# A change to a kernel

A Trainium2 kernel in Tile for eight cores. Each change is traced through the code before it is run; then its result is given, and at the end why.

## The inputs

From the reference program:

~~~python
kernel_name = 'mk_vit_tower_postln_d1_tok_img512_r4_b3beee'
~~~

The reference program's inputs, by name, type and shape, before any split over the cores:

~~~text
x: bfloat16 [128, 64, 64, 3]
L0_tok_conv_w: bfloat16 [16, 16, 15, 128]
L0_tok_conv_b: bfloat16 [128]
L0_tok_gamma: bfloat16 [128]
L0_tok_beta: bfloat16 [128]
L0_tok_dense_w: bfloat16 [128, 128]
L0_tok_dense_b: bfloat16 [128]
L0_attn_w_qkv: bfloat16 [384, 128]
L0_attn_w_o: bfloat16 [128, 128]
L0_ffn_Wr: bfloat16 [128, 4]
L0_ffn_br: bfloat16 [4]
L0_ffn_Wgate: bfloat16 [4, 128, 4]
L0_ffn_bgate: bfloat16 [4, 4]
L0_ffn_W1: bfloat16 [16, 128, 512]
L0_ffn_W3: bfloat16 [16, 128, 512]
L0_ffn_W2: bfloat16 [16, 512, 128]
~~~

## The kernel

This version passes the check below.

~~~python
from concourse import mybir
BF = mybir.dt.bfloat16
F16 = mybir.dt.float16
F32 = mybir.dt.float32
I32 = mybir.dt.int32
ALU = mybir.AluOpType
ACT = mybir.ActivationFunctionType
AX = mybir.AxisListType
def _tap(name, ap):
    pass
def input_shard_spec():
    return {"x": (("core_a", "core_b", "hbm"), None, None, None)}
def _compute(tc, ins, mine, sb, ps, done):
    nc = tc.nc
    V, S, G, T = nc.vector, nc.scalar, nc.gpsimd, nc.tensor
    def sbt(shape, dt, name):
        return sb.tile(shape, dt, name=name)
    x = ins["x"]
    cw4 = ins["L0_tok_conv_w"]
    cwh = cw4[:].rearrange("(h i) j s d -> h (i j) (s d)", h=2)
    X = sbt([128, 8 * 192], BF, "X")
    wt = sbt([128, 5, 2, 384], BF, "wt")
    wh = sbt([128, 2, 128], BF, "wh")
    Xr = sbt([128, 192], BF, "Xr")
    Xh = sbt([128, 4, 2, 64], BF, "Xh")
    warm = sbt([128, 128], BF, "warm")
    ident = sbt([128, 128], F32, "ident")
    tiny = sbt([128, 4], F32, "tiny")
    V.memset(ident[:], 1.0)
    V.memset(warm[:], 0.0)
    V.memset(wt[96:128, 3, 1, :], 0.0)
    V.memset(wt[0:32, 4, 0, :], 0.0)
    V.memset(wt[96:128, 1, :, :], 0.0)
    V.memset(wt[0:1, 2, :, :], 0.0)
    V.memset(wh[:], 0.0)
    V.memset(Xr[:], 0.0)
    V.memset(tiny[:], -0.5)
    nhalf = tiny[:, 0:1]
    V.memset(Xh[:], 0.0)
    V.memset(Xh[0:64, :, 0, 48:49], 1.0)
    def wide(n):
        return warm[:].unsqueeze(1).broadcast_to([128, n, 128])
    xh = x[:].rearrange("b (p h i) w c -> h (b p) (i w c)", p=4, h=2)
    xrow = x[:].rearrange("b i w c -> (b i) (w c)")
    def cslice(rows, cols):
        return cwh[:, rows, cols].rearrange("h p f -> p h f")
    nc.sync.dma_start(out=X[0:64, :], in_=xh[0])
    nc.scalar.dma_start(out=X[64:128, :], in_=xh[1])
    nc.sync.dma_start(out=wt[:, 0, :, :], in_=cslice(slice(0, 128), slice(0, 384)))
    nc.scalar.dma_start(out=wt[0:112, 3, :, :], in_=cslice(slice(16, 128), slice(1152, 1536)))
    nc.sync.dma_start(out=wt[16:128, 4, :, :], in_=cslice(slice(0, 112), slice(1536, 1920)))
    nc.scalar.dma_start(out=wt[0:112, 1, :, :], in_=cslice(slice(1, 113), slice(384, 768)))
    nc.sync.dma_start(out=wt[112:128, 3, 0, :], in_=cwh[1, 0:16, 1152:1536])
    nc.sync.dma_start(out=wt[0:16, 4, 1, :], in_=cwh[0, 112:128, 1536:1920])
    nc.sync.dma_start(out=wt[16:128, 2, :, :], in_=cslice(slice(15, 127), slice(768, 1152)))
    nc.sync.dma_start(out=wt[112:127, 1, :, :], in_=cslice(slice(113, 128), slice(384, 768)))
    nc.sync.dma_start(out=wt[1:16, 2, :, :], in_=cslice(slice(0, 15), slice(768, 1152)))
    qkvb = sbt([128, 3, 128], BF, "qkvb")
    nc.sync.dma_start(out=qkvb[:], in_=ins["L0_attn_w_qkv"][:].rearrange("(s o) i -> o s i", s=3))
    dwb = sbt([128, 128], BF, "dwb")
    nc.sync.dma_start(out=dwb[:], in_=ins["L0_tok_dense_w"][:])
    colb = sbt([128, 4], BF, "colb")
    for i, n in enumerate(("L0_tok_gamma", "L0_tok_beta", "L0_tok_dense_b")):
        nc.sync.dma_start(out=colb[:, i:i + 1], in_=ins[n][:].unsqueeze(1))
    wob = sbt([128, 128], BF, "wob")
    nc.sync.dma_start(out=wob[:], in_=ins["L0_attn_w_o"][:])
    wrb = sbt([128, 20], BF, "wrb")
    nc.sync.dma_start(out=wrb[:, 0:4], in_=ins["L0_ffn_Wr"][:])
    nc.sync.dma_start(out=wrb[:, 4:20].rearrange("d (g e) -> d g e", g=4), in_=ins["L0_ffn_Wgate"][:].rearrange("g d e -> d g e"))
    rbb = sbt([128, 20], BF, "rbb")
    nc.sync.dma_start(out=rbb[:, 0:4], in_=ins["L0_ffn_br"][:].unsqueeze(0).broadcast_to([128, 4]))
    nc.sync.dma_start(out=rbb[:, 4:20], in_=ins["L0_ffn_bgate"][:].rearrange("g e -> (g e)").unsqueeze(0).broadcast_to([128, 16]))
    w1 = sbt([128, 16, 512], BF, "w1")
    w3 = sbt([128, 16, 512], BF, "w3")
    w2 = sbt([128, 16, 512], BF, "w2")
    for q in range(4):
        e = slice(4 * q, 4 * q + 4)
        nc.sync.dma_start(out=w1[:, e, :], in_=ins["L0_ffn_W1"][e].rearrange("e p h -> p e h"))
        nc.sync.dma_start(out=w3[:, e, :], in_=ins["L0_ffn_W3"][e].rearrange("e p h -> p e h"))
        nc.sync.dma_start(out=w2[:, e, :], in_=ins["L0_ffn_W2"][e].rearrange("e (p k) d -> p e (k d)", k=4))
    S.activation(tiny[:, 1:2], tiny[:, 0:1], ACT.Exp)
    pi = sbt([128, 3], I32, "pi")
    G.iota(pi[:, 0:1], pattern=[[0, 1]], base=0, channel_multiplier=1)
    G.affine_select(out=ident[:], in_=ident[:], pattern=[[-1, 128]], compare_op=ALU.is_equal, fill=0.0, base=0, channel_multiplier=1)
    hm = sbt([128, 8, 16], F16, "hm")
    G.memset(hm[:], 1.0)
    G.affine_select(out=hm[:], in_=hm[:], pattern=[[-16, 8], [0, 16]], compare_op=ALU.is_ge, fill=0.0, base=0, channel_multiplier=1)
    G.affine_select(out=hm[:], in_=hm[:], pattern=[[16, 8], [0, 16]], compare_op=ALU.is_ge, fill=0.0, base=15, channel_multiplier=-1)
    nc.gpsimd.dma_start(out=Xr[1:64, :], in_=xrow[15:15 + 16 * 63:16, :])
    nc.gpsimd.dma_start(out=Xr[64:127, :], in_=xrow[16:16 + 16 * 63:16, :])
    for h in range(2):
        nc.gpsimd.dma_start(out=wh[64:112, h, :], in_=cw4[15 * h, :, 9 + 3 * h:12 + 3 * h, :])
    for h in range(2):
        nc.gpsimd.dma_start(out=wh[0:24, h, :], in_=cw4[h * 8:h * 8 + 8, 0, 3:6, :])
        nc.gpsimd.dma_start(out=wh[24:48, h, :], in_=cw4[h * 8:h * 8 + 8, 15, 6:9, :])
    nc.gpsimd.dma_start(out=wh[48:49, 0, :], in_=ins["L0_tok_conv_b"][:].unsqueeze(0))
    avg = sbt([128, 128], F32, "avg")
    G.memset(avg[:], 1.0 / 128)
    vx = sbt([128, 2, 2, 4, 96], F16, "vx")
    G.memset(vx[:], 0.0)
    hm32 = sbt([128, 8, 16], F32, "hm32")
    G.tensor_copy(hm32[:], hm[:])
    dq = sbt([128, 16], F32, "dq")
    def cols(ap):
        return ap.rearrange("p g (b r) -> p g b r", b=2)[:, :, :, 0:16]
    def win(ap, h):
        return ap[:, h // 2, 32 * (h % 2):32 * (h % 2) + 32]
    idb = sbt([128, 128], BF, "idb")
    V.tensor_copy(idb[:], ident[:])
    idh = sbt([128, 128], F16, "idh")
    pm = sbt([128, 4], F32, "pm")
    V.tensor_scalar(out=pi[:, 1:2], in0=pi[:, 0:1], scalar1=3, scalar2=None, op0=ALU.bitwise_and)
    V.tensor_scalar(out=pi[:, 2:3], in0=pi[:, 0:1], scalar1=15, scalar2=None, op0=ALU.bitwise_and)
    pf = sbt([128, 2], F32, "pf")
    V.tensor_copy(pf[:], pi[:, 1:3])
    V.tensor_scalar(out=pm[:, 0:1], in0=pf[:, 0:1], scalar1=0.5, scalar2=None, op0=ALU.is_gt)
    V.tensor_scalar(out=pm[:, 1:2], in0=pf[:, 0:1], scalar1=2.5, scalar2=None, op0=ALU.is_lt)
    V.tensor_scalar(out=pm[:, 2:3], in0=pf[:, 1:2], scalar1=14.5, scalar2=None, op0=ALU.is_lt)
    V.tensor_scalar(out=pm[:, 3:4], in0=pf[:, 1:2], scalar1=0.5, scalar2=None, op0=ALU.is_gt)
    wps = ps.tile([128, 512], F32, name="wps", tag="a")
    for _ in range(7):
        T.matmul(wps[:], warm[:], wide(4), start=True, stop=True)
    X4 = X[:].rearrange("p (i w c) -> p i w c", i=8, w=64)
    Xp = sbt([128, 4, 3, 128], BF, "Xp")
    for c in (0, 1, 2):
        dst = Xp[:, :, c, :].rearrange("p x (i j) -> p i x j", i=8)
        src = X4[:, :, :, c].rearrange("p i (x j) -> p i x j", x=4)
        (S.copy if c == 2 else V.tensor_copy)(dst, src)
    xT = sbt([128, 4, 2, 256], BF, "xT")
    def flip(c, bank, eng):
        xp = ps.tile([128, 4, 2, 64], BF, name="xp", tag=bank)
        for px in range(4):
            src = Xp[:, px, c, :] if c < 3 else Xh[:, px].rearrange("p a k -> p (a k)")
            T.transpose(xp[:, px].rearrange("k h b -> k (h b)"), src, idb[:])
        dst = xT[:, c].rearrange("k h (b x) -> k x h b", x=4)
        (V.tensor_copy if eng is V else S.copy)(dst, xp[:])
    flip(0, "e", V)
    flip(1, "f", S)
    flip(2, "g", V)
    V.tensor_copy(Xh[:, 1:4, 0, 0:24].rearrange("p x (i c) -> p x i c", c=3), X4[:, :, 15:63:16, :].rearrange("p i w c -> p w i c"))
    V.tensor_copy(Xh[:, 0:3, 0, 24:48].rearrange("p x (i c) -> p x i c", c=3), X4[:, :, 16:64:16, :].rearrange("p i w c -> p w i c"))
    for r in range(2):
        pr = slice(64 * r, 64 * r + 64)
        V.tensor_scalar(
            out=Xh[pr, :, 1, 0:48], in0=Xr[pr, :].rearrange("p (x k) -> p x k", x=4),
            scalar1=pm[pr, r:r + 1], scalar2=None, op0=ALU.mult)
    for s in (1, 2):
        V.tensor_scalar(out=wt[:, s], in0=wt[:, s], scalar1=pm[:, s + 1:s + 2], scalar2=None, op0=ALU.mult)
    V.tensor_copy(idh[:], ident[:])
    order = [(s, kt) for s in (0, 3, 4, 1, 2) for kt in range(6)]
    ys_ = [ps.tile([128, 128], F32, name="y", tag="ah"[t]) for t in range(2)]
    def conv():
        for n, (s, kt) in enumerate(order):
            if n % 6 == 0:
                for t in range(2):
                    for (s_, k_) in order[n:n + 6]:
                        T.matmul(ys_[t][:], xT[:, k_ // 2, k_ % 2, t * 128:t * 128 + 128], wt[:, s_, k_ % 2, (k_ // 2) * 128:(k_ // 2) * 128 + 128], start=(n == 0 and k_ == 0), stop=False)
                if n == 6:
                    flip(3, "e", S)
                    setup0()
        for t in range(2):
            for h in range(2):
                T.matmul(ys_[t][:], xT[:, 3, h, t * 128:t * 128 + 128], wh[:, h, :], start=False, stop=(h == 1))
        yield 0.15
        setup1()
        fill(4)
    col = sbt([128, 4], F32, "col")
    dw = sbt([128, 128], F32, "dw")
    voT = sbt([128, 2, 128], F32, "voT")
    wqm = sbt([128, 8, 128], BF, "wqm")
    A = sbt([128, 8, 128], BF, "A")
    wr = sbt([128, 20], F32, "wr")
    rb = sbt([128, 20], F32, "rb")
    wrc = sbt([128, 20], F32, "wrc")
    big = sbt([128, 2, 128], F32, "big")
    hmf = sbt([128, 8], F32, "hmf")
    def setup0():
        V.tensor_copy(hmf[:], hm[:, :, 0])
        V.tensor_reduce(out=dq[:], in_=ident[:].rearrange("p (h q) -> p q h", h=8), axis=AX.X, op=ALU.add)
        for h in range(8):
            if h % 2:
                S.activation(wqm[:, h, :], qkvb[:, 0, :], ACT.Copy, scale=hmf[:, h:h + 1])
            else:
                V.tensor_scalar(out=wqm[:, h, :], in0=qkvb[:, 0, :], scalar1=hmf[:, h:h + 1], scalar2=None, op0=ALU.mult)
        S.copy(dw[:], dwb[:])
        S.copy(col[:, 0:3], colb[:, 0:3])
    def setup1():
        for g in range(2):
            ap_ = ps.tile([128, 4, 128], F32, name="ap_", tag="eg"[g])
            for h in range(4):
                T.matmul(ap_[:, h, :], wqm[:, 4 * g + h, :], qkvb[:, 1, :], start=True, stop=True)
            S.copy(A[:, 4 * g:4 * g + 4, :], ap_[:])
        wtp = ps.tile([128, 2, 128], BF, name="wtp", tag="e")
        T.transpose(wtp[:, 0, :], qkvb[:, 2, :], idb[:])
        T.transpose(wtp[:, 1, :], wob[:], idb[:])
        S.copy(voT[:], wtp[:])
    def setup2():
        S.copy(wr[:], wrb[:])
        S.copy(rb[:], rbb[:])
        wmp = ps.tile([128, 20], F32, name="wmp", tag="h")
        T.matmul(wmp[:], avg[:], wr[:], start=True, stop=True)
        V.tensor_tensor(out=wrc[:], in0=wr[:], in1=wmp[:], op=ALU.subtract)
    def fill(n):
        idle = ps.tile([128, 512], F32, name="idle", tag="f")
        for _ in range(n):
            T.matmul(idle[:, 0:256], warm[:], wide(2), start=True, stop=True)
    def rstd(dst, mvt, eps):
        vv = sb.tile([128, 1], F32, name="vv", bufs=4)
        V.tensor_scalar(out=vv[:], in0=mvt[:, 1:2], scalar1=eps, scalar2=None, op0=ALU.add)
        G.tensor_tensor(out=dst, in0=vv[:], in1=nhalf, op=ALU.pow)
    h2h = sbt([128, 2, 128], F16, "h2h")
    h2T = sbt([128, 256], F16, "h2T")
    tw = sbt([128, 2, 16], F32, "tw")
    routed = set()
    begun = []
    def chain(t):
        def w(shape, name, dt=F32):
            return sb.tile([128] + shape, dt, name=name, bufs=2)
        banks = dict(zip(
            ("yp", "hp", "zp0", "zp1", "vp", "sc", "ptp", "rr", "rq", "cx", "lp", "h2p"),
            ("c", "b", "d", "c", "b", "d", "c", "b", "a", "c", "d", "c") if t == 0 else
            ("g", "h", "h", "g", "e", "h", "g", "f", "e", "g", "e", "g")))
        def pst(name, shape, dt=F32):
            return ps.tile([128] + shape, dt, name=name, tag=banks[name])
        ts = slice(t * 128, (t + 1) * 128)
        y = ys_[t]
        def stats(mvt, src):
            st = w([6], "st")
            V.bn_stats(out=st[:], in_=src)
            yield 0.25
            V.bn_aggr(out=mvt, in_=st[:])
            yield 0.2
        mv = w([2], "mv")
        rs = w([1], "rs")
        yield from stats(mv[:], y[:])
        rstd(rs[:], mv, 1e-3)
        yield 0.95
        yn = w([128], "yn")
        if t == 0:
            V.tensor_scalar(out=yn[:], in0=y[:], scalar1=mv[:, 0:1], scalar2=rs[:], op0=ALU.subtract, op1=ALU.mult)
        else:
            nb = w([1], "nb")
            V.scalar_tensor_tensor(out=nb[:], in0=mv[:, 0:1], scalar=-1.0, in1=rs[:], op0=ALU.mult, op1=ALU.mult)
            S.activation(yn[:], y[:], ACT.Identity, scale=rs[:], bias=nb[:])
        _tap("yn%d" % t, yn[:])
        yield 0.5
        yp = pst("yp", [128])
        T.transpose(yp[:], yn[:], ident[:])
        if t == 1:
            fill(2)
        yield 0.3
        yT = w([128], "yT")
        if t == 0:
            V.tensor_scalar(out=yT[:], in0=yp[:], scalar1=col[:, 0:1], scalar2=col[:, 1:2], op0=ALU.mult, op1=ALU.add)
        else:
            S.activation(yT[:], yp[:], ACT.Identity, scale=col[:, 0:1], bias=col[:, 1:2])
        yield 0.5
        hp = pst("hp", [128])
        T.matmul(hp[:], dw[:], yT[:], start=True, stop=True)
        yield 0.4
        hT = w([128], "hT")
        hTb = w([128], "hTb", BF)
        if t == 0:
            V.tensor_scalar(out=hTb[:], in0=hp[:], scalar1=col[:, 2:3], scalar2=None, op0=ALU.add)
            S.activation(hT[:], hp[:], ACT.Identity, bias=col[:, 2:3], scale=1.0)
        else:
            S.activation(hTb[:], hp[:], ACT.Identity, bias=col[:, 2:3], scale=1.0)
            V.tensor_scalar(out=hT[:], in0=hp[:], scalar1=col[:, 2:3], scalar2=None, op0=ALU.add)
            fill(1)
        _tap("hT%d" % t, hT[:])
        yield 0.4
        Zs = w([8, 8, 16], "Zs", BF)
        for g in range(2):
            zp = pst("zp%d" % g, [4, 8, 16])
            for h in range(4):
                T.matmul(zp[:, h].rearrange("p i q -> p (i q)"), A[:, 4 * g + h, :], hTb[:], start=True, stop=True)
            (V.tensor_copy if g else S.copy)(Zs[:, :, 4 * g:4 * g + 4, :].rearrange("p i h q -> p h i q"), zp[:])
            yield 0.3
        vp = pst("vp", [128])
        T.matmul(vp[:], hT[:], voT[:, 0, :], start=True, stop=True)
        yield 0.5
        vhi = cols(vx[:, t, 0])
        vlo = cols(vx[:, t, 1])
        vph = vp[:].rearrange("p (g b v) -> p g b v", g=4, b=2)
        sc = pst("sc", [8, 16])
        for i in range(8):
            T.matmul(sc[:, i, :], Zs[:, i].rearrange("p h q -> p (h q)"), hTb[:, i * 16:(i + 1) * 16], start=True, stop=True)
        S.copy(vhi, vph)
        if t == 1:
            fill(2)
        yield 0.3
        mx = w([8], "mx_")
        V.tensor_reduce(out=mx[:], in_=sc[:], axis=AX.X, op=ALU.max)
        yield 0.1
        V.tensor_tensor(out=vlo, in0=vph, in1=vhi, op=ALU.subtract)
        yield 0.2
        sm_ = w([8, 16], "sm_")
        V.tensor_tensor(out=sm_[:], in0=sc[:], in1=mx[:].unsqueeze(2).broadcast_to([128, 8, 16]), op=ALU.subtract)
        yield 0.3
        pe = w([8, 16], "pe", F16)
        S.activation(pe[:], sm_[:], ACT.Exp, scale=0.25)
        rr = pst("rr", [128])
        T.matmul(rr[:], hT[:], ident[:], start=True, stop=False, skip_group_check=True)
        rq = pst("rq", [128])
        T.matmul(rq[:], ident[:], hT[:], start=True, stop=False, skip_group_check=True)
        yield 0.3
        ptp = pst("ptp", [128], F16)
        T.transpose(ptp[:], pe[:].rearrange("p i k -> p (i k)"), idh[:])
        yield 0.05
        z = w([8], "z")
        V.tensor_reduce(out=z[:], in_=pe[:], axis=AX.X, op=ALU.add)
        yield 0.2
        pt = w([8, 16], "pt", F16)
        S.copy(pt[:], ptp[:].rearrange("p (h q) -> p h q", h=8))
        yield 0.35
        PT = w([8, 8, 16], "PT", F16)
        for g in range(2):
            V.tensor_tensor(
                out=PT[:, 4 * g:4 * g + 4], in0=pt[:, 4 * g:4 * g + 4, :].unsqueeze(2).broadcast_to([128, 4, 8, 16]),
                in1=hm[:].unsqueeze(1).broadcast_to([128, 4, 8, 16]), op=ALU.mult)
            yield 0.4
        rz = w([8], "rz")
        V.reciprocal(rz[:], z[:])
        yield 0.05
        Dz = w([8, 16], "Dz")
        V.tensor_tensor(
            out=Dz[:], in0=rz[:].unsqueeze(2).broadcast_to([128, 8, 16]), in1=dq[:].unsqueeze(1).broadcast_to([128, 8, 16]), op=ALU.mult)
        cx = pst("cx", [2, 128])
        for h in range(8):
            r = slice(32 * (h // 2), 32 * (h // 2) + 32)
            for k in range(2):
                T.matmul(cx[r, 0, :], win(vx[:, t, k], h), PT[:, h].rearrange("p i q -> p (i q)"), start=(h % 2 + k == 0), stop=(h % 2 + k == 2), skip_group_check=True, tile_position=(0, r.start))
        T.matmul(cx[:, 1, :], hm32[:].rearrange("p h q -> p (h q)"), Dz[:].rearrange("p i q -> p (i q)"), start=True, stop=True, skip_group_check=True)
        rzT = w([128], "rzT")
        S.copy(rzT[:], cx[:, 1, :])
        yield 0.7
        ct = w([128], "ct")
        V.tensor_tensor(out=ct[:], in0=cx[:, 0, :], in1=rzT[:], op=ALU.mult)
        yield 0.4
        T.matmul(rr[:], ct[:], voT[:, 1, :], start=False, stop=True, skip_group_check=True)
        T.matmul(rq[:], voT[:, 1, :], ct[:], start=False, stop=True, skip_group_check=True)
        if t == 1:
            setup2()
        yield 0.4
        mv2 = w([2], "mv2")
        rs2 = w([1], "rs2")
        rT = w([128], "rT")
        S.copy(rT[:], rq[:])
        if t == 1:
            S.activation(tiny[:, 2:3], tiny[:, 0:1], ACT.Silu)
        yield from stats(mv2[:], rr[:])
        rstd(rs2[:], mv2, 1e-5)
        lp = pst("lp", [20])
        T.matmul(lp[:], rT[:], wrc[:], start=True, stop=True)
        yield 0.95
        V.tensor_scalar(out=h2h[:, t, :], in0=rr[:], scalar1=mv2[:, 0:1], scalar2=rs2[:], op0=ALU.subtract, op1=ALU.mult)
        yield 0.35
        lg = w([5, 4], "lg")
        V.scalar_tensor_tensor(
            out=lg[:].rearrange("p g k -> p (g k)"), in0=lp[:], scalar=rs2[:], in1=rb[:], op0=ALU.mult, op1=ALU.add)
        _tap("lg%d" % t, lg[:].rearrange("p g k -> p (g k)"))
        h2p = pst("h2p", [128], F16)
        T.transpose(h2p[:], h2h[:, t, :], idh[:])
        S.copy(h2T[:, ts], h2p[:])
        yield 0.15
        if t == 0:
            ffn(now[0] + 0.1)
            begun.append(t)
        def b4(ap):
            return ap.unsqueeze(2).broadcast_to([128, 5, 4])
        if t == 1:
            yield 4.0
        m1 = w([5], "m1")
        V.tensor_reduce(out=m1[:], in_=lg[:], axis=AX.X, op=ALU.max)
        yield 0.2
        Ls = w([5, 4], "Ls")
        V.tensor_tensor(out=Ls[:], in0=lg[:], in1=b4(m1[:]), op=ALU.subtract)
        yield 0.2
        ee = w([5, 4], "ee")
        i1 = w([5, 4], "i1")
        V.tensor_scalar(out=i1[:], in0=Ls[:], scalar1=0.0, scalar2=None, op0=ALU.is_ge)
        th = w([5, 4], "th")
        S.activation(th[:], Ls[:], ACT.Tanh, scale=0.5)
        yield 0.3
        dn = w([5, 4], "dn")
        V.tensor_scalar(out=dn[:], in0=th[:], scalar1=-1.0, scalar2=1.0, op0=ALU.mult, op1=ALU.add)
        yield 0.2
        rdn = w([5, 4], "rdn")
        V.reciprocal(rdn[:], dn[:])
        yield 0.2
        V.scalar_tensor_tensor(out=ee[:], in0=th[:], scalar=1.0, in1=rdn[:], op0=ALU.add, op1=ALU.mult)
        yield 0.2
        e2 = w([5, 4], "e2")
        V.scalar_tensor_tensor(out=e2[:], in0=i1[:], scalar=-2.0, in1=ee[:], op0=ALU.mult, op1=ALU.add)
        sm = w([5], "sm")
        V.tensor_reduce(out=sm[:], in_=ee[:], axis=AX.X, op=ALU.add)
        yield 0.2
        m2 = w([5], "m2")
        V.tensor_reduce(out=m2[:], in_=e2[:], axis=AX.X, op=ALU.max)
        u = w([5], "u")
        V.tensor_scalar(out=u[:], in0=sm[:], scalar1=0.9, scalar2=-1.0, op0=ALU.mult, op1=ALU.add)
        q1 = w([5], "q1")
        V.tensor_scalar(out=q1[:], in0=sm[:], scalar1=1e-9, scalar2=1.0, op0=ALU.mult, op1=ALU.add)
        yield 0.2
        ac = w([5], "ac")
        V.tensor_tensor(out=ac[:], in0=u[:], in1=m2[:], op=ALU.is_ge)
        i2 = w([5, 4], "i2")
        V.tensor_tensor(out=i2[:], in0=e2[:], in1=b4(m2[:]), op=ALU.is_equal)
        yield 0.2
        m2a = w([5], "m2a")
        V.tensor_tensor(out=m2a[:], in0=ac[:], in1=m2[:], op=ALU.mult)
        yield 0.2
        den = w([5], "den")
        V.tensor_tensor(out=den[:], in0=m2a[:], in1=q1[:], op=ALU.add)
        a2 = w([5, 4], "a2")
        V.tensor_tensor(out=a2[:], in0=i2[:], in1=b4(m2a[:]), op=ALU.mult)
        yield 0.2
        rd = w([5], "rd")
        V.reciprocal(rd[:], den[:])
        a12 = w([5, 4], "a12")
        V.tensor_tensor(out=a12[:], in0=a2[:], in1=i1[:], op=ALU.add)
        yield 0.2
        aw = w([5, 4], "aw")
        V.tensor_tensor(out=aw[:], in0=a12[:], in1=b4(rd[:]), op=ALU.mult)
        yield 0.2
        V.scalar_tensor_tensor(
            out=tw[:, t, :].rearrange("p (g k) -> p g k", k=4), in0=aw[:, 1:5, :], scalar=0.5,
            in1=aw[:, 0, :].unsqueeze(2).broadcast_to([128, 4, 4]), op0=ALU.mult, op1=ALU.mult)
        routed.add(t)
        _tap("tw%d" % t, tw[:, t, :])
        yield 0.1
    def ffn(base):
        h1, h3, sg, gg, yp, yo = {}, {}, {}, {}, {}, {}
        late, ready = [], []
        def up1(n):
            t, e = divmod(n, 16)
            h1[n] = ps.tile([128, 4, 128], F32, name="h1", tag="ab"[n % 2])
            for k in range(4):
                T.matmul(h1[n][:, k, :], w1[:, e, k::4], h2T[:, t * 128:t * 128 + 128], start=True, stop=True)
        def silu(n):
            sg[n] = sb.tile([128, 4, 128], BF, name="sg", bufs=4)
            S.activation(sg[n][:], h1[n][:], ACT.Silu)
        def up3(n):
            t, e = divmod(n, 16)
            h3[n] = ps.tile([128, 4, 128], F32, name="h3", tag="cd"[n % 2])
            for k in range(4):
                T.matmul(h3[n][:, k, :], w3[:, e, k::4], h2T[:, t * 128:t * 128 + 128], start=True, stop=True)
        def gate(n):
            gg[n] = sb.tile([128, 4, 128], BF, name="gg", bufs=4)
            V.tensor_tensor(out=gg[n][:], in0=h3[n][:], in1=sg[n][:], op=ALU.mult)
        def down(n):
            e = n % 16
            yp[n] = ps.tile([128, 128], F32, name="yp2", tag="ef"[n % 2])
            for k in range(4):
                T.matmul(yp[n][:], gg[n][:, k, :], w2[:, e, k * 128:(k + 1) * 128], start=(k == 0), stop=(k == 3))
        def scale(n):
            t, e = divmod(n, 16)
            if e == 15:
                return
            yo[n] = sb.tile([128, 128], F16, name="yo", bufs=8)
            if t in routed:
                S.activation(yo[n][:], yp[n][:], ACT.Copy, scale=tw[:, t, e:e + 1])
            else:
                S.copy(yo[n][:], yp[n][:])
                late.append(n)
        def add(n):
            ready.append(n)
            while ready and ready[0] // 16 in routed:
                k = ready.pop(0)
                t, e = divmod(k, 16)
                if e == 15:
                    V.scalar_tensor_tensor(out=big[:, t, :], in0=yp[k][:], scalar=tw[:, t, 15:16], in1=big[:, t, :], op0=ALU.mult, op1=ALU.add)
                    start(last(t), 0.25)
                    return
                if k in late:
                    G.tensor_tensor(out=yo[k][:], in0=yo[k][:], in1=tw[:, t, e:e + 1].to_broadcast([128, 128]), op=ALU.mult)
                G.tensor_tensor(out=big[:, t, :], in0=h2h[:, t, :] if e == 0 else big[:, t, :], in1=yo[k][:], op=ALU.add)
        for n in range(32):
            for delay, step in ((0.0, up1), (0.45, silu), (0.85, up3), (1.3, gate), (2.45, down), (2.9, scale), (3.3, add)):
                at(base + 0.8 * n + delay, step, n)
    def last(t):
        st = sb.tile([128, 6], F32, name="st3", bufs=2)
        mv3 = sb.tile([128, 2], F32, name="mv3", bufs=2)
        rs3 = sb.tile([128, 1], F32, name="rs3", bufs=2)
        V.bn_stats(out=st[:], in_=big[:, t, :])
        yield 0.3
        V.bn_aggr(out=mv3[:], in_=st[:])
        yield 0.2
        rstd(rs3[:], mv3, 1e-5)
        yield 1.0
        V.tensor_scalar(out=mine[t][:], in0=big[:, t, :], scalar1=mv3[:, 0:1], scalar2=rs3[:], op0=ALU.subtract, op1=ALU.mult)
        done(t)
        yield 0.1
    queue = []
    def start(gen, delay):
        queue.append([now[0] + delay, len(queue), gen])
    def at(time, fn, *args):
        def once():
            fn(*args)
            yield 0.0
        queue.append([time, len(queue), once()])
    now = [0.0]
    start(conv(), 0.0)
    start(chain(0), 0.2)
    start(chain(1), 0.5)
    while queue:
        item = min(queue, key=lambda q: (q[0], q[1]))
        now[0] = item[0]
        try:
            item[0] += next(item[2])
        except StopIteration:
            queue.remove(item)
def kernel(tc, ins, outs):
    nc = tc.nc
    o = outs[0][:].rearrange("(r t b) k f -> t (b k) r f", r=8, t=2)
    with tc.sbuf_pool(name="sbuf", bufs=1) as sb, tc.psum_pool(name="psum", bufs=1) as ps:
        mine = [sb.tile([128, 128], BF, name="mine%d" % t) for t in range(2)]
        every = [sb.tile([128, 8, 128], BF, name="every%d" % t) for t in range(2)]
        def done(t):
            with tc.collective(replica_groups=[list(range(8))], shared_outs=[every[t][:]], sems=1) as cc:
                (recv,) = cc.sems
                cc.remote_dma_broadcast_einops(every[t][:], mine[t][:], remote_sem=recv, repeat="R p f -> S p R f")
                cc.wait_inc(recv, 16, acquire=[every[t][:]])
            nc.sync.dma_start(out=o[t], in_=every[t][:])
        with tc.manual_schedule(engines={mybir.EngineType.PE, mybir.EngineType.Activation, mybir.EngineType.DVE}):
            _compute(tc, ins, mine, sb, ps, done)
~~~

## The check

Each version is built for the chip and then run in the instruction-level simulator with its race detector on. The run must end, and the outputs must be finite and agree with the reference within bounds. A version can fail by a data race, a semaphore race, a deadlock, NaN or inf, wrong values, a read of memory that it has not written, or a refusal by the build. The simulator fills memory that was never written with NaN and refuses most reads of bytes that still belong to an earlier tile. Tile gives a tile its slot at its first write; tiles of one tag take their slots in the order in which the code first writes them, while other ready work may be reordered; a deadlock over slots is found when the kernel is built.

## Change 1, to the kernel above

~~~diff
--- before.py
+++ after.py
@@ -161,9 +161,6 @@
         for t in range(2):
             for h in range(2):
                 T.matmul(ys_[t][:], xT[:, 3, h, t * 128:t * 128 + 128], wh[:, h, :], start=False, stop=(h == 1))
-        yield 0.15
-        setup1()
-        fill(4)
     col = sbt([128, 4], F32, "col")
     dw = sbt([128, 128], F32, "dw")
     voT = sbt([128, 2, 128], F32, "voT")
@@ -194,14 +191,17 @@
         T.transpose(wtp[:, 0, :], qkvb[:, 2, :], idb[:])
         T.transpose(wtp[:, 1, :], wob[:], idb[:])
         S.copy(voT[:], wtp[:])
-    def setup2():
+    def wcopy():
         S.copy(wr[:], wrb[:])
         S.copy(rb[:], rbb[:])
+    def wcent():
         wmp = ps.tile([128, 20], F32, name="wmp", tag="h")
         T.matmul(wmp[:], avg[:], wr[:], start=True, stop=True)
         V.tensor_tensor(out=wrc[:], in0=wr[:], in1=wmp[:], op=ALU.subtract)
+    def preload():
+        S.activation(tiny[:, 2:3], tiny[:, 0:1], ACT.Silu)
     def fill(n):
-        idle = ps.tile([128, 512], F32, name="idle", tag="f")
+        idle = ps.tile([128, 256], F32, name="idle", tag="h" if "rr" in D[1] else "f")
         for _ in range(n):
             T.matmul(idle[:, 0:256], warm[:], wide(2), start=True, stop=True)
     def rstd(dst, mvt, eps):
@@ -213,222 +213,193 @@
     tw = sbt([128, 2, 16], F32, "tw")
     routed = set()
     begun = []
-    def chain(t):
-        def w(shape, name, dt=F32):
-            return sb.tile([128] + shape, dt, name=name, bufs=2)
-        banks = dict(zip(
-            ("yp", "hp", "zp0", "zp1", "vp", "sc", "ptp", "rr", "rq", "cx", "lp", "h2p"),
-            ("c", "b", "d", "c", "b", "d", "c", "b", "a", "c", "d", "c") if t == 0 else
-            ("g", "h", "h", "g", "e", "h", "g", "f", "e", "g", "e", "g")))
-        def pst(name, shape, dt=F32):
-            return ps.tile([128] + shape, dt, name=name, tag=banks[name])
-        ts = slice(t * 128, (t + 1) * 128)
-        y = ys_[t]
-        def stats(mvt, src):
-            st = w([6], "st")
-            V.bn_stats(out=st[:], in_=src)
-            yield 0.25
-            V.bn_aggr(out=mvt, in_=st[:])
-            yield 0.2
-        mv = w([2], "mv")
-        rs = w([1], "rs")
-        yield from stats(mv[:], y[:])
-        rstd(rs[:], mv, 1e-3)
-        yield 0.95
-        yn = w([128], "yn")
+    banks = [dict(zip(
+        ("y", "yp", "hp", "zp0", "zp1", "vp", "sc", "ptp", "rr", "rq", "cx", "lp", "h2p"), k))
+        for k in ("acbdcbdcbacdc", "hghhgehgfegeg")]
+    D = [{"y": ys_[t]} for t in range(2)]
+    def w(t, name, shape, dt=F32):
+        D[t][name] = sb.tile([128] + shape, dt, name=name, bufs=2)
+        return D[t][name][:]
+    def pw(t, name, shape, dt=F32):
+        D[t][name] = ps.tile([128] + shape, dt, name=name, tag=banks[t][name])
+        return D[t][name][:]
+    def stats(t, src, k):
+        V.bn_stats(out=w(t, "st" + k, [6]), in_=D[t][src][:])
+    def aggr(t, k, eps):
+        V.bn_aggr(out=w(t, "mv" + k, [2]), in_=D[t]["st" + k][:])
+        rstd(w(t, "rs" + k, [1]), D[t]["mv" + k], eps)
+    def norm1(t):
+        d = D[t]
+        mv, rs = d["mv1"], d["rs1"]
+        yn = w(t, "yn", [128])
         if t == 0:
-            V.tensor_scalar(out=yn[:], in0=y[:], scalar1=mv[:, 0:1], scalar2=rs[:], op0=ALU.subtract, op1=ALU.mult)
+            V.tensor_scalar(out=yn, in0=d["y"][:], scalar1=mv[:, 0:1], scalar2=rs[:], op0=ALU.subtract, op1=ALU.mult)
         else:
-            nb = w([1], "nb")
-            V.scalar_tensor_tensor(out=nb[:], in0=mv[:, 0:1], scalar=-1.0, in1=rs[:], op0=ALU.mult, op1=ALU.mult)
-            S.activation(yn[:], y[:], ACT.Identity, scale=rs[:], bias=nb[:])
-        _tap("yn%d" % t, yn[:])
-        yield 0.5
-        yp = pst("yp", [128])
-        T.transpose(yp[:], yn[:], ident[:])
-        if t == 1:
-            fill(2)
-        yield 0.3
-        yT = w([128], "yT")
+            V.scalar_tensor_tensor(out=w(t, "nb", [1]), in0=mv[:, 0:1], scalar=-1.0, in1=rs[:], op0=ALU.mult, op1=ALU.mult)
+            S.activation(yn, d["y"][:], ACT.Identity, scale=rs[:], bias=d["nb"][:])
+        _tap("yn%d" % t, yn)
+    def turn1(t):
+        T.transpose(pw(t, "yp", [128]), D[t]["yn"][:], ident[:])
+    def affine(t):
+        yT, yp = w(t, "yT", [128]), D[t]["yp"][:]
         if t == 0:
-            V.tensor_scalar(out=yT[:], in0=yp[:], scalar1=col[:, 0:1], scalar2=col[:, 1:2], op0=ALU.mult, op1=ALU.add)
+            V.tensor_scalar(out=yT, in0=yp, scalar1=col[:, 0:1], scalar2=col[:, 1:2], op0=ALU.mult, op1=ALU.add)
         else:
-            S.activation(yT[:], yp[:], ACT.Identity, scale=col[:, 0:1], bias=col[:, 1:2])
-        yield 0.5
-        hp = pst("hp", [128])
-        T.matmul(hp[:], dw[:], yT[:], start=True, stop=True)
-        yield 0.4
-        hT = w([128], "hT")
-        hTb = w([128], "hTb", BF)
+            S.activation(yT, yp, ACT.Identity, scale=col[:, 0:1], bias=col[:, 1:2])
+    def dense(t):
+        T.matmul(pw(t, "hp", [128]), dw[:], D[t]["yT"][:], start=True, stop=True)
+    def bias16(t):
+        hTb, hp = w(t, "hTb", [128], BF), D[t]["hp"][:]
         if t == 0:
-            V.tensor_scalar(out=hTb[:], in0=hp[:], scalar1=col[:, 2:3], scalar2=None, op0=ALU.add)
-            S.activation(hT[:], hp[:], ACT.Identity, bias=col[:, 2:3], scale=1.0)
+            V.tensor_scalar(out=hTb, in0=hp, scalar1=col[:, 2:3], scalar2=None, op0=ALU.add)
         else:
-            S.activation(hTb[:], hp[:], ACT.Identity, bias=col[:, 2:3], scale=1.0)
-            V.tensor_scalar(out=hT[:], in0=hp[:], scalar1=col[:, 2:3], scalar2=None, op0=ALU.add)
-            fill(1)
-        _tap("hT%d" % t, hT[:])
-        yield 0.4
-        Zs = w([8, 8, 16], "Zs", BF)
-        for g in range(2):
-            zp = pst("zp%d" % g, [4, 8, 16])
-            for h in range(4):
-                T.matmul(zp[:, h].rearrange("p i q -> p (i q)"), A[:, 4 * g + h, :], hTb[:], start=True, stop=True)
-            (V.tensor_copy if g else S.copy)(Zs[:, :, 4 * g:4 * g + 4, :].rearrange("p i h q -> p h i q"), zp[:])
-            yield 0.3
-        vp = pst("vp", [128])
-        T.matmul(vp[:], hT[:], voT[:, 0, :], start=True, stop=True)
-        yield 0.5
-        vhi = cols(vx[:, t, 0])
-        vlo = cols(vx[:, t, 1])
-        vph = vp[:].rearrange("p (g b v) -> p g b v", g=4, b=2)
-        sc = pst("sc", [8, 16])
+            S.activation(hTb, hp, ACT.Identity, bias=col[:, 2:3], scale=1.0)
+    def bias32(t):
+        S.activation(w(t, "hT", [128]), D[t]["hp"][:], ACT.Identity, bias=col[:, 2:3], scale=1.0)
+        _tap("hT%d" % t, D[t]["hT"][:])
+    def zmm(t, g):
+        zp = pw(t, "zp%d" % g, [4, 8, 16])
+        for h in range(4):
+            T.matmul(zp[:, h].rearrange("p i q -> p (i q)"), A[:, 4 * g + h, :], D[t]["hTb"][:], start=True, stop=True)
+    def zcopy(t, g):
+        Zs = w(t, "Zs", [8, 8, 16], BF) if g == 0 else D[t]["Zs"][:]
+        (V.tensor_copy if g else S.copy)(Zs[:, :, 4 * g:4 * g + 4, :].rearrange("p i h q -> p h i q"), D[t]["zp%d" % g][:])
+    def scores(t):
+        sc = pw(t, "sc", [8, 16])
         for i in range(8):
-            T.matmul(sc[:, i, :], Zs[:, i].rearrange("p h q -> p (h q)"), hTb[:, i * 16:(i + 1) * 16], start=True, stop=True)
-        S.copy(vhi, vph)
-        if t == 1:
-            fill(2)
-        yield 0.3
-        mx = w([8], "mx_")
-        V.tensor_reduce(out=mx[:], in_=sc[:], axis=AX.X, op=ALU.max)
-        yield 0.1
-        V.tensor_tensor(out=vlo, in0=vph, in1=vhi, op=ALU.subtract)
-        yield 0.2
-        sm_ = w([8, 16], "sm_")
-        V.tensor_tensor(out=sm_[:], in0=sc[:], in1=mx[:].unsqueeze(2).broadcast_to([128, 8, 16]), op=ALU.subtract)
-        yield 0.3
-        pe = w([8, 16], "pe", F16)
-        S.activation(pe[:], sm_[:], ACT.Exp, scale=0.25)
-        rr = pst("rr", [128])
-        T.matmul(rr[:], hT[:], ident[:], start=True, stop=False, skip_group_check=True)
-        rq = pst("rq", [128])
-        T.matmul(rq[:], ident[:], hT[:], start=True, stop=False, skip_group_check=True)
-        yield 0.3
-        ptp = pst("ptp", [128], F16)
-        T.transpose(ptp[:], pe[:].rearrange("p i k -> p (i k)"), idh[:])
-        yield 0.05
-        z = w([8], "z")
-        V.tensor_reduce(out=z[:], in_=pe[:], axis=AX.X, op=ALU.add)
-        yield 0.2
-        pt = w([8, 16], "pt", F16)
-        S.copy(pt[:], ptp[:].rearrange("p (h q) -> p h q", h=8))
-        yield 0.35
-        PT = w([8, 8, 16], "PT", F16)
-        for g in range(2):
-            V.tensor_tensor(
-                out=PT[:, 4 * g:4 * g + 4], in0=pt[:, 4 * g:4 * g + 4, :].unsqueeze(2).broadcast_to([128, 4, 8, 16]),
-                in1=hm[:].unsqueeze(1).broadcast_to([128, 4, 8, 16]), op=ALU.mult)
-            yield 0.4
-        rz = w([8], "rz")
-        V.reciprocal(rz[:], z[:])
-        yield 0.05
-        Dz = w([8, 16], "Dz")
+            T.matmul(sc[:, i, :], D[t]["Zs"][:, i].rearrange("p h q -> p (h q)"), D[t]["hTb"][:, i * 16:(i + 1) * 16], start=True, stop=True)
+    def values(t):
+        T.matmul(pw(t, "vp", [128]), D[t]["hT"][:], voT[:, 0, :], start=True, stop=True)
+    def vsplit(t, k):
+        vph = D[t]["vp"][:].rearrange("p (g b v) -> p g b v", g=4, b=2)
+        if k == 0:
+            S.copy(cols(vx[:, t, 0]), vph)
+        else:
+            V.tensor_tensor(out=cols(vx[:, t, 1]), in0=vph, in1=cols(vx[:, t, 0]), op=ALU.subtract)
+    def rowmax(t):
+        V.tensor_reduce(out=w(t, "mx", [8]), in_=D[t]["sc"][:], axis=AX.X, op=ALU.max)
+    def submax(t):
+        V.tensor_tensor(out=w(t, "sm_", [8, 16]), in0=D[t]["sc"][:], in1=D[t]["mx"][:].unsqueeze(2).broadcast_to([128, 8, 16]), op=ALU.subtract)
+    def expo(t):
+        S.activation(w(t, "pe", [8, 16], F16), D[t]["sm_"][:], ACT.Exp, scale=0.25)
+    def turn2(t):
+        T.transpose(pw(t, "ptp", [128], F16), D[t]["pe"][:].rearrange("p i k -> p (i k)"), idh[:])
+    def ptcopy(t):
+        S.copy(w(t, "pt", [8, 16], F16), D[t]["ptp"][:].rearrange("p (h q) -> p h q", h=8))
+    def resid(t, k):
+        if k == 0:
+            T.matmul(pw(t, "rr", [128]), D[t]["hT"][:], ident[:], start=True, stop=False, skip_group_check=True)
+        else:
+            T.matmul(pw(t, "rq", [128]), ident[:], D[t]["hT"][:], start=True, stop=False, skip_group_check=True)
+    def zsum(t):
+        V.tensor_reduce(out=w(t, "z", [8]), in_=D[t]["pe"][:], axis=AX.X, op=ALU.add)
+    def zinv(t):
+        V.reciprocal(w(t, "rz", [8]), D[t]["z"][:])
+        G.tensor_tensor(
+            out=w(t, "Dz", [8, 16]), in0=D[t]["rz"][:].unsqueeze(2).broadcast_to([128, 8, 16]),
+            in1=dq[:].unsqueeze(1).broadcast_to([128, 8, 16]), op=ALU.mult)
+    def spread(t, g):
+        PT = w(t, "PT", [8, 8, 16], F16) if g == 0 else D[t]["PT"][:]
         V.tensor_tensor(
-            out=Dz[:], in0=rz[:].unsqueeze(2).broadcast_to([128, 8, 16]), in1=dq[:].unsqueeze(1).broadcast_to([128, 8, 16]), op=ALU.mult)
-        cx = pst("cx", [2, 128])
-        for h in range(8):
+            out=PT[:, 4 * g:4 * g + 4], in0=D[t]["pt"][:, 4 * g:4 * g + 4, :].unsqueeze(2).broadcast_to([128, 4, 8, 16]),
+            in1=hm[:].unsqueeze(1).broadcast_to([128, 4, 8, 16]), op=ALU.mult)
+    def mix(t, g):
+        cx = pw(t, "cx", [2, 128]) if g == 0 else D[t]["cx"][:]
+        for h in range(4 * g, 4 * g + 4):
             r = slice(32 * (h // 2), 32 * (h // 2) + 32)
             for k in range(2):
-                T.matmul(cx[r, 0, :], win(vx[:, t, k], h), PT[:, h].rearrange("p i q -> p (i q)"), start=(h % 2 + k == 0), stop=(h % 2 + k == 2), skip_group_check=True, tile_position=(0, r.start))
-        T.matmul(cx[:, 1, :], hm32[:].rearrange("p h q -> p (h q)"), Dz[:].rearrange("p i q -> p (i q)"), start=True, stop=True, skip_group_check=True)
-        rzT = w([128], "rzT")
-        S.copy(rzT[:], cx[:, 1, :])
-        yield 0.7
-        ct = w([128], "ct")
-        V.tensor_tensor(out=ct[:], in0=cx[:, 0, :], in1=rzT[:], op=ALU.mult)
-        yield 0.4
-        T.matmul(rr[:], ct[:], voT[:, 1, :], start=False, stop=True, skip_group_check=True)
-        T.matmul(rq[:], voT[:, 1, :], ct[:], start=False, stop=True, skip_group_check=True)
-        if t == 1:
-            setup2()
-        yield 0.4
-        mv2 = w([2], "mv2")
-        rs2 = w([1], "rs2")
-        rT = w([128], "rT")
-        S.copy(rT[:], rq[:])
-        if t == 1:
-            S.activation(tiny[:, 2:3], tiny[:, 0:1], ACT.Silu)
-        yield from stats(mv2[:], rr[:])
-        rstd(rs2[:], mv2, 1e-5)
-        lp = pst("lp", [20])
-        T.matmul(lp[:], rT[:], wrc[:], start=True, stop=True)
-        yield 0.95
-        V.tensor_scalar(out=h2h[:, t, :], in0=rr[:], scalar1=mv2[:, 0:1], scalar2=rs2[:], op0=ALU.subtract, op1=ALU.mult)
-        yield 0.35
-        lg = w([5, 4], "lg")
-        V.scalar_tensor_tensor(
-            out=lg[:].rearrange("p g k -> p (g k)"), in0=lp[:], scalar=rs2[:], in1=rb[:], op0=ALU.mult, op1=ALU.add)
-        _tap("lg%d" % t, lg[:].rearrange("p g k -> p (g k)"))
-        h2p = pst("h2p", [128], F16)
-        T.transpose(h2p[:], h2h[:, t, :], idh[:])
-        S.copy(h2T[:, ts], h2p[:])
-        yield 0.15
-        if t == 0:
-            ffn(now[0] + 0.1)
-            begun.append(t)
+                T.matmul(cx[r, 0, :], win(vx[:, t, k], h), D[t]["PT"][:, h].rearrange("p i q -> p (i q)"), start=(h % 2 + k == 0), stop=(h % 2 + k == 2), skip_group_check=True, tile_position=(0, r.start))
+    def zmat(t):
+        T.matmul(D[t]["cx"][:, 1, :], hm32[:].rearrange("p h q -> p (h q)"), D[t]["Dz"][:].rearrange("p i q -> p (i q)"), start=True, stop=True, skip_group_check=True)
+    def zcol(t):
+        S.copy(w(t, "rzT", [128]), D[t]["cx"][:, 1, :])
+    def ctx(t):
+        V.tensor_tensor(out=w(t, "ct", [128]), in0=D[t]["cx"][:, 0, :], in1=D[t]["rzT"][:], op=ALU.mult)
+    def outp(t, k):
+        if k == 0:
+            T.matmul(D[t]["rr"][:], D[t]["ct"][:], voT[:, 1, :], start=False, stop=True, skip_group_check=True)
+        else:
+            T.matmul(D[t]["rq"][:], voT[:, 1, :], D[t]["ct"][:], start=False, stop=True, skip_group_check=True)
+    def rcopy(t):
+        S.copy(w(t, "rT", [128]), D[t]["rq"][:])
+    def logit(t):
+        T.matmul(pw(t, "lp", [20]), D[t]["rT"][:], wrc[:], start=True, stop=True)
+    def norm2(t):
+        V.tensor_scalar(out=h2h[:, t, :], in0=D[t]["rr"][:], scalar1=D[t]["mv2"][:, 0:1], scalar2=D[t]["rs2"][:], op0=ALU.subtract, op1=ALU.mult)
+    def turn3(t):
+        T.transpose(pw(t, "h2p", [128], F16), h2h[:, t, :], idh[:])
+        S.copy(h2T[:, t * 128:t * 128 + 128], D[t]["h2p"][:])
+    def route(t):
+        def n(name, shape=(5, 4)):
+            return sb.tile([128] + list(shape), F32, name=name, bufs=2)
         def b4(ap):
             return ap.unsqueeze(2).broadcast_to([128, 5, 4])
-        if t == 1:
-            yield 4.0
-        m1 = w([5], "m1")
+        lg = n("lg")
+        V.scalar_tensor_tensor(
+            out=lg[:].rearrange("p g k -> p (g k)"), in0=D[t]["lp"][:], scalar=D[t]["rs2"][:], in1=rb[:], op0=ALU.mult, op1=ALU.add)
+        _tap("lg%d" % t, lg[:].rearrange("p g k -> p (g k)"))
+        yield
+        m1 = n("m1", (5,))
         V.tensor_reduce(out=m1[:], in_=lg[:], axis=AX.X, op=ALU.max)
-        yield 0.2
-        Ls = w([5, 4], "Ls")
+        yield
+        Ls = n("Ls")
         V.tensor_tensor(out=Ls[:], in0=lg[:], in1=b4(m1[:]), op=ALU.subtract)
-        yield 0.2
-        ee = w([5, 4], "ee")
-        i1 = w([5, 4], "i1")
+        th = n("th")
+        S.activation(th[:], Ls[:], ACT.Tanh, scale=0.5)
+        yield
+        i1 = n("i1")
         V.tensor_scalar(out=i1[:], in0=Ls[:], scalar1=0.0, scalar2=None, op0=ALU.is_ge)
-        th = w([5, 4], "th")
-        S.activation(th[:], Ls[:], ACT.Tanh, scale=0.5)
-        yield 0.3
-        dn = w([5, 4], "dn")
+        yield
+        dn = n("dn")
         V.tensor_scalar(out=dn[:], in0=th[:], scalar1=-1.0, scalar2=1.0, op0=ALU.mult, op1=ALU.add)
-        yield 0.2
-        rdn = w([5, 4], "rdn")
+        yield
+        rdn = n("rdn")
         V.reciprocal(rdn[:], dn[:])
-        yield 0.2
+        yield
+        ee = n("ee")
         V.scalar_tensor_tensor(out=ee[:], in0=th[:], scalar=1.0, in1=rdn[:], op0=ALU.add, op1=ALU.mult)
-        yield 0.2
-        e2 = w([5, 4], "e2")
+        yield
+        e2 = n("e2")
         V.scalar_tensor_tensor(out=e2[:], in0=i1[:], scalar=-2.0, in1=ee[:], op0=ALU.mult, op1=ALU.add)
-        sm = w([5], "sm")
+        sm = n("sm", (5,))
         V.tensor_reduce(out=sm[:], in_=ee[:], axis=AX.X, op=ALU.add)
-        yield 0.2
-        m2 = w([5], "m2")
+        yield
+        m2 = n("m2", (5,))
         V.tensor_reduce(out=m2[:], in_=e2[:], axis=AX.X, op=ALU.max)
-        u = w([5], "u")
+        u = n("u", (5,))
         V.tensor_scalar(out=u[:], in0=sm[:], scalar1=0.9, scalar2=-1.0, op0=ALU.mult, op1=ALU.add)
-        q1 = w([5], "q1")
+        q1 = n("q1", (5,))
         V.tensor_scalar(out=q1[:], in0=sm[:], scalar1=1e-9, scalar2=1.0, op0=ALU.mult, op1=ALU.add)
-        yield 0.2
-        ac = w([5], "ac")
+        yield
+        ac = n("ac", (5,))
         V.tensor_tensor(out=ac[:], in0=u[:], in1=m2[:], op=ALU.is_ge)
-        i2 = w([5, 4], "i2")
+        i2 = n("i2")
         V.tensor_tensor(out=i2[:], in0=e2[:], in1=b4(m2[:]), op=ALU.is_equal)
-        yield 0.2
-        m2a = w([5], "m2a")
+        yield
+        m2a = n("m2a", (5,))
         V.tensor_tensor(out=m2a[:], in0=ac[:], in1=m2[:], op=ALU.mult)
-        yield 0.2
-        den = w([5], "den")
+        yield
+        den = n("den", (5,))
         V.tensor_tensor(out=den[:], in0=m2a[:], in1=q1[:], op=ALU.add)
-        a2 = w([5, 4], "a2")
+        a2 = n("a2")
         V.tensor_tensor(out=a2[:], in0=i2[:], in1=b4(m2a[:]), op=ALU.mult)
-        yield 0.2
-        rd = w([5], "rd")
+        yield
+        rd = n("rd", (5,))
         V.reciprocal(rd[:], den[:])
-        a12 = w([5, 4], "a12")
+        a12 = n("a12")
         V.tensor_tensor(out=a12[:], in0=a2[:], in1=i1[:], op=ALU.add)
-        yield 0.2
-        aw = w([5, 4], "aw")
+        yield
+        aw = n("aw")
         V.tensor_tensor(out=aw[:], in0=a12[:], in1=b4(rd[:]), op=ALU.mult)
-        yield 0.2
+        yield
         V.scalar_tensor_tensor(
             out=tw[:, t, :].rearrange("p (g k) -> p g k", k=4), in0=aw[:, 1:5, :], scalar=0.5,
             in1=aw[:, 0, :].unsqueeze(2).broadcast_to([128, 4, 4]), op0=ALU.mult, op1=ALU.mult)
         routed.add(t)
         _tap("tw%d" % t, tw[:, t, :])
-        yield 0.1
+    def paced(gen, gap):
+        for _ in gen:
+            yield gap
     def ffn(base):
         h1, h3, sg, gg, yp, yo = {}, {}, {}, {}, {}, {}
         late, ready = [], []
@@ -455,7 +426,7 @@
                 T.matmul(yp[n][:], gg[n][:, k, :], w2[:, e, k * 128:(k + 1) * 128], start=(k == 0), stop=(k == 3))
         def scale(n):
             t, e = divmod(n, 16)
-            if e == 15:
+            if e > 12:
                 return
             yo[n] = sb.tile([128, 128], F16, name="yo", bufs=8)
             if t in routed:
@@ -468,10 +439,11 @@
             while ready and ready[0] // 16 in routed:
                 k = ready.pop(0)
                 t, e = divmod(k, 16)
-                if e == 15:
-                    V.scalar_tensor_tensor(out=big[:, t, :], in0=yp[k][:], scalar=tw[:, t, 15:16], in1=big[:, t, :], op0=ALU.mult, op1=ALU.add)
-                    start(last(t), 0.25)
-                    return
+                if e > 12:
+                    V.scalar_tensor_tensor(out=big[:, t, :], in0=yp[k][:], scalar=tw[:, t, e:e + 1], in1=big[:, t, :], op0=ALU.mult, op1=ALU.add)
+                    if e == 15:
+                        start(last(t), 0.25)
+                    continue
                 if k in late:
                     G.tensor_tensor(out=yo[k][:], in0=yo[k][:], in1=tw[:, t, e:e + 1].to_broadcast([128, 128]), op=ALU.mult)
                 G.tensor_tensor(out=big[:, t, :], in0=h2h[:, t, :] if e == 0 else big[:, t, :], in1=yo[k][:], op=ALU.add)
@@ -500,9 +472,27 @@
             yield 0.0
         queue.append([time, len(queue), once()])
     now = [0.0]
-    start(conv(), 0.0)
-    start(chain(0), 0.2)
-    start(chain(1), 0.5)
+    def run(*steps):
+        for fn, *args in steps:
+            fn(*args)
+    conv()
+    run((stats, 0, "y", "1"), (setup1,), (aggr, 0, "1", 1e-3), (stats, 1, "y", "1"), (aggr, 1, "1", 1e-3), (fill, 3),
+        (norm1, 0), (norm1, 1), (turn1, 0), (affine, 0), (fill, 1), (turn1, 1), (affine, 1), (wcopy,),
+        (dense, 0), (bias16, 0), (dense, 1), (bias16, 1),
+        (zmm, 0, 0), (zmm, 0, 1), (zcopy, 0, 0), (zcopy, 0, 1), (bias32, 0), (bias32, 1), (zmm, 1, 0), (zmm, 1, 1), (zcopy, 1, 0), (zcopy, 1, 1),
+        (scores, 0), (rowmax, 0), (values, 0), (vsplit, 0, 0), (submax, 0), (expo, 0), (vsplit, 0, 1),
+        (scores, 1), (rowmax, 1), (values, 1), (turn2, 0), (ptcopy, 0), (submax, 1), (expo, 1), (vsplit, 1, 0),
+        (zsum, 0), (zinv, 0), (resid, 0, 0), (spread, 0, 0), (turn2, 1), (ptcopy, 1), (spread, 0, 1), (vsplit, 1, 1),
+        (resid, 0, 1), (resid, 1, 0), (resid, 1, 1), (zsum, 1), (zinv, 1), (spread, 1, 0),
+        (mix, 0, 0), (mix, 0, 1), (zmat, 0), (zcol, 0), (spread, 1, 1), (ctx, 0), (mix, 1, 0), (mix, 1, 1), (zmat, 1), (zcol, 1),
+        (outp, 0, 0), (stats, 0, "rr", "2"), (outp, 0, 1), (rcopy, 0), (ctx, 1), (outp, 1, 0), (outp, 1, 1), (aggr, 0, "2", 1e-5), (wcent,),
+        (stats, 1, "rr", "2"), (aggr, 1, "2", 1e-5), (rcopy, 1), (preload,), (fill, 4), (logit, 0), (fill, 1),
+        (norm2, 0), (logit, 1), (turn3, 0))
+    ffn(0.1)
+    start(paced(route(0), 0.2), 0.0)
+    start(paced(route(1), 0.2), 0.1)
+    at(0.5, norm2, 1)
+    at(2.0, turn3, 1)
     while queue:
         item = min(queue, key=lambda q: (q[0], q[1]))
         now[0] = item[0]
~~~

### Trace

1. Hunks in diff order.
 - `conv()` loses `yield 0.15`, `setup1()`, `fill(4)`.
 - `setup2` splits into `wcopy` (S copies into `wr`, `rb`) and `wcent` (`wmp`, PSUM tag h, and `wrc`). `preload` takes over the Silu on `tiny[:, 2:3]`.
 - `fill` makes a [128, 256] `idle` tile, tag h if `"rr" in D[1]`, else f.
 - `chain(t)` becomes step functions over dicts `D[t]`, with tags from "acbdcbdcbacdc" and "hghhgehgfegeg". `Dz` moves from V to G. `hT` for t=1 moves from V to S.
 - Routing becomes the generator `route(t)`, driven by `paced`.
 - In `ffn`, `scale` returns for e > 12 and `add` uses V for e = 13, 14, 15, with `continue` in place of `return`.
 - The driver is now `conv()`, one `run(...)` list, then the timed queue.

2. Does `conv()` still execute when called plainly? The only yield printed in it is `yield 0.15`, which is removed, so it is an ordinary function. It calls `flip(3, "e", S)` and `setup0()`, both defined before the call. `fill` looks up `D` at call time, and `D` is built before `run`. `setup2` and `chain` have no callers left. `for fn, *args in steps` handles `(setup1,)` with empty args. All names resolve.

3. Tag strings. There are 13 names and 13 letters in each. t=0: y a, yp c, hp b, zp0 d, zp1 c, vp b, sc d, ptp c, rr b, rq a, cx c, lp d, h2p c. t=1: y h, yp g, hp h, zp0 h, zp1 g, vp e, sc h, ptp g, rr f, rq e, cx g, lp e, h2p g. Every tag has one slot. PE, ACT and DVE keep program order under `manual_schedule`. A tile still accessed after the next tile of its tag is first written would therefore deadlock the build, so each tag must be walked.

4. Tags a, b, c, d.
 - a: wps, y0 (last read `(norm1, 0)`), rq0 (written `(resid, 0, 1)`, last read `(rcopy, 0)`), then h1[0] at 0.1. Disjoint.
 - b: hp0 (reads `bias16`, `bias32` 0), vp0 at `(values, 0)` which follows `(bias32, 0)`, last read `(vsplit, 0, 1)`; rr0 at `(resid, 0, 0)`, last read `(norm2, 0)`; h1[1] at 0.9. Disjoint.
 - c: yp0 read by `affine`; zp1 read by `(zcopy, 0, 1)`; ptp0 read by `(ptcopy, 0)`; cx0 last read by `(ctx, 0)`; h2p0 copied inside `turn3`; h3[0] at 0.95. Disjoint.
 - d: zp0; sc0 last read `(submax, 0)`; lp0 written `(logit, 0)`, read by the first step of `route(0)` at 0.0; h3[1] at 0.1+0.8+0.85 = 1.75. Disjoint.

5. Tags e, f, g, h.
 - e: the flips, `ap_`, `wtp`, each copied out before the next; vp1 last read `(vsplit, 1, 1)`, listed just before `(resid, 0, 1), (resid, 1, 0), (resid, 1, 1)`; rq1 last read `(rcopy, 1)`, before `(logit, 1)`; lp1 read by `route(1)` at 0.1; yp2[0] at 2.55.
 - f: the flip, two idles, rr1 from `(resid, 1, 0)`, last read `norm2` of t=1 at 0.5; yp2[1] at 3.35.
 - g: flip, ap_, yp1, zp1, ptp1, cx1 (last read `(ctx, 1)`), h2p1 at 2.0.
 - h: y1 last read `(norm1, 1)`, before `(dense, 1)`; hp1 last read `(bias32, 1)`, before `(zmm, 1, 0)`; zp0, then sc1 last read `(submax, 1)`; wmp from `wcent`; then idles.

6. Could `fill` land on a live rr1? `(fill, 4)` and `(fill, 1)` after `resid` find `"rr" in D[1]` and take tag h, where `wmp`'s read (`V.tensor_tensor` into `wrc`) is already listed. The earlier fills take f before rr1 exists. This closes, and it is exactly where the old fixed tag f would have collided.

7. Open accumulation groups. rr0 in b, rq0 in a, rr1 in f and rq1 in e stay open from `resid` to `outp`. The Trainium skill's PSUM page says a `first_mm` clears bits over its whole bank and the quadrants written. Between `resid` and `outp`, matmuls target c, g (cx, zmat) and nothing in a, b, e or f. `wcent`, `fill` and `logit` follow all `outp` steps; lp1 enters e only after rq1 is finished. The partial sums survive.

8. cx bits. Heads 2j and 2j+1 share quadrant j with `start` only at `h % 2 + k == 0`. Split by g, heads 0 to 3 fill partitions 0–63 and heads 4 to 7 fill 64–127. `zmat` with start=True comes after both `mix` calls and clears bits, not data; nothing accumulates in cx after it. The values stay.

9. Writers before reads. `A` and `voT` come from `setup1`, listed before `zmm` and `values`. `hT` from `bias32` precedes `values` and `resid`. `PT` comes from both `spread` calls before `mix`: `(spread, 0, 1)` precedes `(mix, 0, 0)`, and `(spread, 1, 1)` precedes `(mix, 1, 0)`. `Dz` precedes `zmat`. `wrc` precedes `(logit, 0)`, and `wr` and `rb` come from `wcopy`. `mv2` and `rs2` precede `norm2`. In `norm1`, `w(t, "nb", [1])` is stored in the same dict `d` that is read next. Nothing reads unwritten bytes.

10. Is `Dz` on G legal? Inputs `rz` and `dq` are fp32 SBUF and the output is SBUF; no PSUM operand, which the skill forbids for GpSimd. Tile supplies the DVE to Pool to PE semaphores, and all producers are earlier, so no cycle arises. `bias32` on S reads PSUM and writes fp32 SBUF with a pointer bias, which is legal.

11. SBUF tags. `st1`, `st2`, `mv1`, `rs1` each get two uses with bufs=2; `last` keeps `st3`, `mv3`, `rs3`. `vv` has six uses over four buffers, with short lives. Growth is tens of bytes.

12. Routing time. `route` has 14 yields, so `tw` for t=0 is written at 14 × 0.2 = 2.8 and for t=1 at 2.9. `scale(0)` runs at 0.1+2.9 = 3.0, so t is always in `routed` and `late` stays empty. The read of `tw` is written beforehand.

13. `add` for n = 0, 13, 15, 31. n=0: G adds `h2h` and `yo`. n=13: `scale` returned early, so `yo[13]` does not exist, but the `e > 12` branch precedes any use of `yo` and reads `yp[13]`. Tag f is rewritten by `down(15)` at 0.8·15+2.45 = 14.45 plus base, after `add(13)` at 0.8·13+3.3 = 13.7 plus base. `big` passes from G (e=12) to V (e=13); Tile orders it. V waits only on G, which waits on an earlier S scale. n=15: starts `last(0)`, and `continue` finds `ready` empty. n=31 does the same for t=1.

14. h2T for t=1 is written at 2.0; `up1(16)` reads it at 0.1+12.8 = 12.9. `norm2` of t=1 at 0.5 precedes that transpose. The collective code is unchanged.

15. No fault was found. The riskiest access is bank e and f reuse around `resid` and `fill`; `tag="h" if "rr" in D[1] else "f"` and the placement of `(vsplit, 1, 1)` before `(resid, 1, 1)` close it. Arithmetic is the same or closer to fp32. The forecast is a pass.

Verdict before the run: it passes the check (chance of passing: 90 in 100).

### Result

The version passed the check.

## Why change 1 passed

A near version deadlocked:

~~~text
concourse.bass_interp.DeadlockException: Deadlock detected!
Tile zp0_415 (needed by I-416, InstMatmult from kernel.py::263) is waiting for a slot of tag 'h' of pool 'psum' (bufs=1); all of that tag's slots are held by hp_396.
If the tiles on a line above must be live at the same time, raise bufs= for their tag or give some of them another tag.
Core 0, ins I-417, InstMatmult from kernel.py::263 deadlocked waiting for instruction I-416, InstMatmult from kernel.py::263 to start in instruction I-417
Core 0, ins I-418, InstMatmult from kernel.py::263 deadlocked waiting for instruction I-417, InstMatmult from kernel.py::263 to start in instruction I-418
[cut]
~~~

From that version to this one:

~~~diff
--- before.py
+++ after.py
@@ -480,6 +480,6 @@
         (norm1, 0), (norm1, 1), (turn1, 0), (affine, 0), (fill, 1), (turn1, 1), (affine, 1), (wcopy,),
         (dense, 0), (bias16, 0), (dense, 1), (bias16, 1),
-        (zmm, 0, 0), (zmm, 0, 1), (zcopy, 0, 0), (zcopy, 0, 1), (bias32, 0), (zmm, 1, 0), (zmm, 1, 1), (zcopy, 1, 0), (zcopy, 1, 1),
-        (scores, 0), (rowmax, 0), (values, 0), (vsplit, 0, 0), (bias32, 1), (submax, 0), (expo, 0), (vsplit, 0, 1),
+        (zmm, 0, 0), (zmm, 0, 1), (zcopy, 0, 0), (zcopy, 0, 1), (bias32, 0), (bias32, 1), (zmm, 1, 0), (zmm, 1, 1), (zcopy, 1, 0), (zcopy, 1, 1),
+        (scores, 0), (rowmax, 0), (values, 0), (vsplit, 0, 0), (submax, 0), (expo, 0), (vsplit, 0, 1),
         (scores, 1), (rowmax, 1), (values, 1), (turn2, 0), (ptcopy, 0), (submax, 1), (expo, 1), (vsplit, 1, 0),
         (zsum, 0), (zinv, 0), (resid, 0, 0), (spread, 0, 0), (turn2, 1), (ptcopy, 1), (spread, 0, 1), (vsplit, 1, 1),
~~~

The decisive spot is tag `h`, which has one slot. For t=1 the letters "hghhgehgfegeg" put `y`, `hp`, `zp0` and `sc` there. `hp` has two readers, `bias16` and `bias32`. For t=1 both run on the ScalarE queue, and `zmm(1, 0)` first writes `zp0` in the same slot.

The list keeps it right by placing `(bias32, 1)` before `(zmm, 1, 0)`, so the last read of `hp` precedes the write that needs its slot.

The near version put `(bias32, 1)` after `(vsplit, 0, 0)`. Its message says `zp0_415` waits for tag `h`, held by `hp_396`. `zp0` of t=0 has tag `d`, so this is t=1. In that order `bias32(1)` stands behind `zcopy(1, 0)` on the in-order Activation queue. That copy reads `zp0`, whose matmul waits for `hp` to be released. The slot wait comes from the message, and the cycle through `zcopy` from the code.

The rule is the check's statement of slot handling: a tile takes its slot at its first write, in code order. `manual_schedule` names PE, Activation and DVE; that it keeps their program order is likely, and the near run fits it. In the kernel before the change, `chain(1)` wrote `hT` from `hp` before its `zp0` matmuls, which gave the same protection.

On a chip. No chip run of this version is shown, and a pass in the simulator leaves that open.

The trace in hindsight. The forecast was right. Step 5 decided it: "hp1 last read `(bias32, 1)`, before `(zmm, 1, 0)`" is the order that the near version broke.

Step 13 is false in "V waits only on G": that instruction also reads `yp[k]`, written by PE in `down`, and `tw`, written on V. The added wait forms no cycle, because `down(13)` is issued before `add(13)`, and so is everything that `down(13)` waits for. Step 15's "The riskiest access is bank e and f reuse" is a judgement that no run tests; the order that a small edit of the list broke is on bank h. Step 3 is too broad in "would therefore deadlock the build": a late access only makes the next tile's first write wait, and the deadlock needs that access to wait in turn for the write, for example by standing on an in-order queue behind the write itself or behind something that waits for it, as `bias32(1)` stood behind `zcopy(1, 0)` in the near version.

The pass settles the walk over tags `a` to `h` at the build, where a deadlock over slots is found, and the open groups of step 7 in the simulator. Step 6's collision with a fixed tag `f` is not run.

To carry over. When per-chain code is flattened into one step list with single-slot PSUM tags, place every reader of a tile, the second reader included, ahead of the step that first writes the next tile of that tag, and check this on each in-order queue.
